# A change to a kernel

A Trainium2 kernel in raw Bass. Each change is traced through the code before it is run; then its result is given, and at the end why.

## The inputs

From the reference program:

~~~python
kernel_name = 'mk_vit_tower_cls_d2_tok_img1024_r4_f848ba'
~~~

The reference program's inputs, by name, type and shape:

~~~text
x: float32 [16, 3, 96, 96]
cls_tok: float32 [1, 1, 256]
L0_tok_W: float32 [256, 768]
L0_tok_b: float32 [256]
L0_tok_cls_token: float32 [1, 1, 256]
L0_tok_pos_embed: float32 [1, 37, 256]
L0_attn_Wq: float32 [256, 256]
L0_attn_Wk: float32 [256, 256]
L0_attn_Wv: float32 [256, 256]
L0_attn_Wo: float32 [256, 256]
L0_attn_lambda_q1: float32 [16]
L0_attn_lambda_k1: float32 [16]
L0_attn_lambda_q2: float32 [16]
L0_attn_lambda_k2: float32 [16]
L0_attn_ln_w: float32 [32]
L0_attn_ln_b: float32 [32]
L0_ffn_weight: float32 [256, 256]
L0_ffn_disha: float32 [64, 256]
L1_attn_q_proj: float32 [256, 256]
L1_attn_k_proj: float32 [256, 256]
L1_attn_v_proj: float32 [256, 256]
L1_attn_o_proj: float32 [256, 256]
L1_ffn_W_router: float32 [256, 4]
L1_ffn_W1: float32 [4, 256, 1024]
L1_ffn_b1: float32 [4, 1024]
L1_ffn_Wo: float32 [1024, 256]
L1_ffn_bo: float32 [256]
L1_ffn_ln_gamma: float32 [256]
L1_ffn_ln_beta: float32 [256]
~~~

## The kernel

This version passes the check below. Parts that the changes do not touch are left out, as marked.

~~~python
from contextlib import ExitStack
import math
import numpy as np
import concourse.bass as bass
from concourse import mybir
F32 = mybir.dt.float32
F32R = mybir.dt.float32r
BF16 = mybir.dt.bfloat16
ALU = mybir.AluOpType
ACT = mybir.ActivationFunctionType
AX = mybir.AxisListType.X
P = 128
B, CIN, IMG, PATCH = 16, 3, 96, 16
NP = IMG // PATCH
PD = CIN * PATCH * PATCH
S = NP * NP + 2
E = 256
EC = E // P
PC = PD // P
G = 2
GB = B // G
TT = 102
GT = 3
GN = GT * TT
NT = G * GT
N = G * GN
H0, D0 = 8, 16
H1, D1 = 16, 16
HC = H1 // EC
KT = 3
KC = -(-H1 // KT)
KR = KT * S
VW = D1 + 1
NX = 4
FF = 1024
FC = FF // P
PAIRS = B // 2
HALF = 64
LAMBDA_INIT = 0.8 - 0.6 * math.exp(-0.3 * 12)
RMS_EPS, LN_EPS, LN_EPS_OUT = 1e-8, 1e-5, 1e-12
SCALE0 = 1.0 / D0 ** 0.25
SCALE1 = 1.0 / D1 ** 0.5
MASKED = -1e30
NORMS = 5
NV = 4
ROWS = 3 + NP * NP + 1
PAIR_EARLY = {NT: 0, NT + 1: 1}
KEYS_EARLY = {(NT - 1, 0): (0, (0, 1, 2)), (NT - 1, 1): (0, (3, 4, 5)), (NT - 1, 2): (0, (6, 7)),
              (NT - 1, 3): (1, (0, 1, 2)), (NT - 1, 4): (1, (3, 4, 5, 6, 7))}
QK_LATE = {0: (2, 3), 1: (0,), 2: (1,)}
def route_steps(slot):
    return [(i, slot - 2 * i) for i in reversed(range(GT)) if 0 <= slot - 2 * i < 4]
def pair_routes(p, half):
    return route_steps(2 * (p - PAIRS // G) + half) if p >= PAIRS // G else []
def tower_kernel(nc, patches, tok_w, rows, sel, wqkv, rope, lam, lnwb, wo0, wf, disha, wq1, wk1, wv1,
                 wo1, hmask, vmask, vones, causal, rowsel, ident_in, wr, w1, b1, low, wo2, tail, out):
    with ExitStack() as ctx:
        def sb(name, shape, dt=F32):
            return ctx.enter_context(nc.sbuf_tensor(name, shape, dt))
        def sem(name):
            return ctx.enter_context(nc.semaphore(name))
        bank = [ctx.enter_context(nc.psum_tensor(f"bank{i}", [P, 512], F32)) for i in range(8)]
# ... lines 63 to 103 left out
        hT = pool_b[:, :].rearrange("p (c n) -> p c n", c=FC)
        patches_sb = pool_b[:, 0:PC * N].rearrange("p (t c n) -> p t c n", t=NT, c=PC)
        ms = sb("ms", [P, 2, 2, H0])
        x3 = sb("x3", [P, 2, 2, EC, KT, S])
# ... lines 108 to 119 left out
        def sb_early(name, shape, dt=F32):
            return early.enter_context(nc.sbuf_tensor(name, shape, dt))
        tok_w_sb = sb_early("tok_w_sb", [P, PC, E])
        rows_sb = sb_early("rows_sb", [ROWS, E])
        sel_sb = sb_early("sel_sb", [ROWS, N])
        wqkv_sb = sb_early("wqkv_sb", [P, EC, 3 * E])
        rope_sb = sb_early("rope_sb", [P, NT, 2, D0])
        wo0_sb = sb_early("wo0_sb", [P, EC, E])
        wf_sb = sb_early("wf_sb", [P, EC, E])
        disha_sb = sb_early("disha_sb", [P, E])
        xT0 = sb_early("xT0", [P, EC, TT])
        xTf = sb_early("xTf", [P, EC, TT])
        km0 = sb_early("km0", [P, EC * GB * HC * S])
        prod = sb_early("prod", [P, 2, H0, H0, D0])
        prodv = prod[:, :, :, :, :].rearrange("p a n m d -> p (a n m d)").rearrange(
            "p (n e m) -> p n e m", n=H0, m=H0)
        qk = sb_early("qk", [P, 2 * E])
        qk_c = sb_early("qk_c", [P, 2 * E])
        qk_s = sb_early("qk_s", [P, 2 * E])
        v0 = sb_early("v0", [P, 2, E])
        s0 = sb_early("s0", [P, 2, H0, H0])
        small = sb_early("small", [P, 4, 2, H0])
        amix = sb_early("amix", [P, H0, H0])
        att = sb_early("att", [P, E])
        attsq = sb_early("attsq", [P, E])
        attn_n = sb_early("attn_n", [P, E])
        aT = sb_early("aT", [P, EC, TT])
        km = [b[:, 0:EC * GB * HC * S].rearrange("p (c b h k) -> p c b h k", c=EC, b=GB, h=HC)
              for b in (km0, pool_b)]
        early.close()
        xm_hi = sb("xm_hi", [P, EC, NX, N], F32R)
        xm_lo = sb("xm_lo", [P, EC, NX, N], F32R)
        w_hi = sb("w_hi", [P, 2, EC * NX, P], F32R)
        w_lo = sb("w_lo", [P, 2, EC * NX, P], F32R)
        x3_hi = sb("x3_hi", [P, 2, EC, TT], F32R)
        x3_lo = sb("x3_lo", [P, 2, EC, TT])
        xbo = sb("xbo", [P, 2, E])
        hb = sb("hb", [P, 2, E])
        y = sb("y", [P, 2, E])
        yo = sb("yo", [P, 2, E])
        d_patch = [sem(f"d_patch{t}") for t in range(NT)]
        d_tok, d_rows, d_sel = sem("d_tok"), sem("d_rows"), sem("d_sel")
        d_id, d_qkv, d_rope, d_small, d_w0, d_l1 = (
            sem("d_id"), sem("d_qkv"), sem("d_rope"), sem("d_small"), sem("d_w0"), sem("d_l1"))
        d_w1, d_tail = sem("d_w1"), sem("d_tail")
        d_out = [sem("d_out0"), sem("d_out1")]
        s_setup = sem("s_setup")
        dve_setup = sem("dve_setup")
        s_lam = sem("s_lam")
        s_lame = sem("s_lame")
        s_v = sem("s_v")
        s_p = sem("s_p")
        proj_done, h_ready = sem("proj_done"), sem("h_ready")
        var_ready = [sem(f"var_ready{k}") for k in range(NORMS)]
        rstd_ready = [sem(f"rstd_ready{k}") for k in range(NORMS)]
        xn_ready = [sem(f"xn_ready{k}") for k in range(NORMS)]
        turned = [sem(f"turned{k}") for k in range(5)]
        copied = [sem(f"copied{k}") for k in range(5)]
        qkv_done, qkv_copied = sem("qkv_done"), sem("qkv_copied")
        rope_s_ready, rope_ready, prod1_ready = sem("rope_s_ready"), sem("rope_ready"), sem("prod1_ready")
        prodv_mine = sem("prodv_mine")
        s0_ready, p0_ready = sem("s0_ready"), sem("p0_ready")
        amix_ready, prodv_ready = sem("amix_ready"), sem("prodv_ready")
        att_ready, sq_ready, ms_ready, rms_ready = sem("att_ready"), sem("sq_ready"), sem("ms_ready"), sem("rms_ready")
        attn_ready = sem("attn_ready")
        wo_done, wo_added = sem("wo_done"), sem("wo_added")
        ffn_done, ffn_added = sem("ffn_done"), sem("ffn_added")
        wo1_done, wo1_added = sem("wo1_done"), sem("wo1_added")
        qk1_done, qk1_copied = sem("qk1_done"), sem("qk1_copied")
        x3_ready = sem("x3_ready")
        v1_done, v1_copied = sem("v1_done"), sem("v1_copied")
        s1_done, s1_sub, p1_ready = sem("s1_done"), sem("s1_sub"), sem("p1_ready")
        pt_done, pt_copied_a, pt_copied_v = sem("pt_done"), sem("pt_copied_a"), sem("pt_copied_v")
        pv_done, pv_copied, on_ready = sem("pv_done"), sem("pv_copied"), sem("on_ready")
        ot_done, ot_copied = sem("ot_done"), sem("ot_copied")
        logit_done, oh_ready, ohb_done = sem("logit_done"), sem("oh_ready"), sem("ohb_done")
        xm_ready, ohT_copied = sem("xm_ready"), sem("ohT_copied")
        w_hi_ready, w_lo_ready, b1_ready = sem("w_hi_ready"), sem("w_lo_ready"), sem("b1_ready")
        x3_split = sem("x3_split")
        ff_done, ff_ready, y_done = sem("ff_done"), sem("ff_ready"), sem("y_done")
        xbo_ready, hb_ready, yo_ready, y_taken = sem("xbo_ready"), sem("hb_ready"), sem("yo_ready"), sem("y_taken")
        def tile_cols(t):
            return slice(t * TT, (t + 1) * TT)
        def pair_cols(p, i):
            b = 2 * p + i
            at = (b // GB) * GN + (b % GB) * S
            return slice(at, at + S)
        block = ctx.enter_context(nc.Block())
        @block.sync
        def _(sp):
            sp.dma_start(tok_w_sb[:], tok_w).then_inc(d_tok, 16)
            sp.dma_start(patches_sb[:, 0], patches[:, 0]).then_inc(d_patch[0], 16)
            sp.dma_start(rows_sb[:], rows).then_inc(d_rows, 16)
            sp.dma_start(sel_sb[:], sel).then_inc(d_sel, 16)
            sp.dma_start(ident[:], ident_in).then_inc(d_id, 16)
            sp.dma_start(wqkv_sb[:], wqkv).then_inc(d_qkv, 16)
            sp.dma_start(rope_sb[0:TT], rope).then_inc(d_rope, 16)
            for dst, src in ((lam_sb, lam), (lnwb_sb, lnwb), (hmask_sb, hmask), (vmask_sb, vmask),
                             (causal_f, causal), (rowsel_f, rowsel), (disha_sb, disha)):
                sp.dma_start(dst[:], src).then_inc(d_small, 16)
            sp.dma_start(wo0_sb[:], wo0).then_inc(d_w0, 16)
            sp.dma_start(wf_sb[:], wf).then_inc(d_w0, 16)
            for t in range(1, NT):
                sp.dma_start(patches_sb[:, t], patches[:, t]).then_inc(d_patch[t], 16)
            for dst, src in ((wq1_sb, wq1), (wk1_sb, wk1), (wv1_sb, wv1), (wo1_sb, wo1), (vb, vones),
                             (wr_sb, wr), (b1_sb, b1), (low_sb, low)):
                sp.dma_start(dst[:], src).then_inc(d_l1, 16)
            sp.dma_start(w1_sb[:], w1).then_inc(d_w1, 16)
            sp.dma_start(wo2_sb[:], wo2).then_inc(d_w1, 16)
            sp.dma_start(tail_sb[:], tail).then_inc(d_tail, 16)
            for t in range(NT):
                sp.wait_ge(yo_ready, t + 1)
                sp.dma_start(out[tile_cols(t), :], yo[0:TT, t % 2, :]).then_inc(d_out[t % 2], 16)
            sp.wait_ge(d_out[0], 16 * (NT // 2))
            sp.wait_ge(d_out[1], 16 * (NT // 2))
        @block.tensor
        def _(pe):
            mm = nc.tensor.matmul
            def turn(k, t, src, psum, rows_=TT):
                for c in range(EC):
                    last = nc.tensor.transpose(psum[:, c * P:c * P + rows_], src[0:rows_, c * P:(c + 1) * P],
                                               ident[0:rows_, 0:rows_])
                last.then_inc(turned[k], 1)
            def project(t):
                pe.wait_ge(d_patch[t], 16)
                if t:
                    pe.wait_ge(h_ready, t)
                for c in range(PC):
                    mm(bank[2][0:TT, 0:E], patches_sb[:, t, c, :], tok_w_sb[:, c, :],
                       start=(c == 0), stop=False)
                mm(bank[2][0:TT, 0:E], sel_sb[:, tile_cols(t)], rows_sb[:, :],
                   start=False, stop=True).then_inc(proj_done, 1)
            def to_qkv(t):
                pe.wait_ge(xn_ready[0], t + 1)
                if t:
                    pe.wait_ge(copied[0], t)
                turn(0, t, xn[:, t, :], bank[4])
                pe.wait_ge(copied[0], t + 1)
                if t:
                    pe.wait_ge(qkv_copied, 2 * t)
                for c in range(EC):
                    last = mm(bank[0][0:TT, :], xT0[:, c, :], wqkv_sb[:, c, 0:2 * E],
                              start=(c == 0), stop=(c == EC - 1))
                last.then_inc(qkv_done, 1)
                for c in range(EC):
                    last = mm(bank[1][0:TT, 0:E], xT0[:, c, :], wqkv_sb[:, c, 2 * E:3 * E],
                              start=(c == 0), stop=(c == EC - 1))
                last.then_inc(qkv_done, 1)
            def to_wo(t):
                pe.wait_ge(attn_ready, t + 1)
                if t:
                    pe.wait_ge(copied[2], t)
                turn(1, t, attn_n, bank[5])
                pe.wait_ge(copied[1], t + 1)
                if t:
                    pe.wait_ge(ffn_added, t)
                else:
                    pe.wait_ge(d_w0, 32)
                    pe.wait_ge(s_setup, 1)
                for c in range(EC):
                    last = mm(bank[3][0:TT, 0:E], aT[:, c, :], wo0_sb[:, c, :], start=(c == 0), stop=(c == EC - 1))
                last.then_inc(wo_done, 1)
            def to_ffn(t):
                pe.wait_ge(xn_ready[1], t + 1)
                turn(2, t, xn[:, t, :], bank[5])
                pe.wait_ge(copied[2], t + 1)
                pe.wait_ge(wo_added, t + 1)
                for c in range(EC):
                    last = mm(bank[3][0:TT, 0:E], xTf[:, c, :], wf_sb[:, c, :], start=(c == 0), stop=(c == EC - 1))
                last.then_inc(ffn_done, 1)
            def to_second(t):
                pe.wait_ge(xn_ready[2], t + 1)
                if t:
                    pe.wait_ge(copied[3], t)
                turn(3, t, xn[:, t, :], bank[6])
            def qk_unit(g, i, o):
                w, c_out = (wq1_sb, i) if i < EC else (wk1_sb, i - EC)
                if g and i == EC:
                    pe.wait_ge(copied[3], NT)
                if g and i < EC:
                    pe.wait_ge(qk1_copied, 2 * EC + i + 1)
                for c in range(EC):
                    last = mm(o[:, 0:GN], w[:, c, c_out * P:(c_out + 1) * P],
                              x1T[:, c, g * GN:(g + 1) * GN], start=(c == 0), stop=(c == EC - 1))
                last.then_inc(qk1_done, 1)
            def values(p):
                pe.wait_ge(x3_ready, p + 1)
                if p:
                    pe.wait_ge(v1_copied, p)
                for i in range(2):
                    for c in range(EC):
                        last = mm(bank[7][0:KR, i * E:(i + 1) * E],
                                  x3[:, p % 2, i, c, :, :].rearrange("p j k -> p (j k)"), wv1_sb[:, c, :],
                                  start=(c == 0), stop=(c == EC - 1))
                last.then_inc(v1_done, 1)
            def scores(p):
                g = 2 * p // GB
                pe.wait_ge(qk1_copied, 2 * EC * (g + 1))
                if p:
                    pe.wait_ge(s1_sub, p)
                for c in range(EC):
                    o = bank[c][:, 0:HC * S]
                    mm(o, rowsel_sb[:, :], causal_sb[:, :].unsqueeze(1).to_broadcast([S, HC, S]),
                       start=True, stop=False, skip_group_check=True)
                    for i in range(2):
                        b = (2 * p + i) % GB
                        last = mm(bank[c][HALF * i:HALF * i + S, 0:HC * S], qT[:, g, c, b * S:(b + 1) * S],
                                  km[g][:, c, b, :, :], start=False, stop=(i == 1), skip_group_check=True)
                last.then_inc(s1_done, 1)
            def turn_probs(p):
                pe.wait_ge(p1_ready, p + 1)
                if p:
                    pe.wait_ge(pv_copied, p)
                else:
                    pe.wait_ge(ffn_added, NT)
                pf = prob[:, p % 2, :, :, :].rearrange("p c h k -> p (c h k)")
                for c in range(KC):
                    r = KR if c < KC - 1 else S
                    last = nc.tensor.transpose(bank[2 + c // 4][0:r, (c % 4) * P:(c % 4 + 1) * P],
                                               pf[:, c * KR:c * KR + r], ident[:, :])
                last.then_inc(pt_done, 1)
            def mix_values(p):
                pe.wait_ge(pt_copied_a, p + 1)
                pe.wait_ge(pt_copied_v, p + 1)
                pe.wait_ge(v1_copied, p + 1)
                for c in range(KC):
                    r, w = (KR, KT * VW) if c < KC - 1 else (S, VW)
                    at = (c % 4) * 2 * KT * VW
                    o = bank[2 + c // 4][0:HALF + S, at:at + 2 * KT * VW].rearrange("p (i w) -> p i w", i=2)
                    last = mm(o[:, :, 0:w], pT[0:r, p % 2, c, 0:HALF + S],
                              vb[0:r, p % 2, c, :, :, :].rearrange("p i j w -> p i (j w)")[:, :, 0:w],
                              start=True, stop=True)
                last.then_inc(pv_done, 1)
            def turn_mixed(p):
                pe.wait_ge(on_ready, p + 1)
                if p:
                    pe.wait_ge(ot_copied, p)
                for c in range(EC):
                    last = nc.tensor.transpose(bank[4][:, c * P:(c + 1) * P], on[:, p % 2, c * P:(c + 1) * P],
                                               ident[:, :])
                last.then_inc(ot_done, 1)
            def route(t, step_):
                if step_ == 0:
                    if t % GT == 0:
                        pe.wait_ge(ot_copied, (t // GT + 1) * PAIRS // G)
                        pe.wait_ge(qk1_copied, 2 * EC * G)
                    if t:
                        pe.wait_ge(copied[4], t)
                    for c in range(EC):
                        last = mm(bank[5][0:TT, 0:E], aT1[:, c, tile_cols(t)], wo1_sb[:, c, :],
                                  start=(c == 0), stop=(c == EC - 1))
                    last.then_inc(wo1_done, 1)
                elif step_ == 1:
                    pe.wait_ge(xn_ready[3], t + 1)
                    turn(4, t, xn[:, t, :], bank[5])
                elif step_ == 2:
                    pe.wait_ge(copied[4], t + 1)
                    if t:
                        pe.wait_ge(xm_ready, t)
                        pe.wait_ge(ohT_copied, t)
                    for c in range(EC):
                        last = mm(bank[6][0:TT, 0:NX], x3T[:, c, tile_cols(t)], wr_sb[:, c, :],
                                  start=(c == 0), stop=(c == EC - 1))
                    last.then_inc(logit_done, 1)
                else:
                    pe.wait_ge(oh_ready, t + 1)
                    for e in range(NX):
                        mm(bank[6][:, e * TT:(e + 1) * TT], oh[0:TT, t % 2, 0, e:e + 1].to_broadcast([TT, P]),
                           identb[0:TT, 0:TT], start=True, stop=True)
                    mm(bank[6][0:2 * NX, NX * TT:NX * TT + TT],
                       oh[0:TT, t % 2, :, :].rearrange("p a x -> p (a x)"), identb[0:TT, 0:TT],
                       start=True, stop=True).then_inc(ohb_done, 1)
            for s_, n in ((d_tok, 16), (d_rows, 16), (d_sel, 16)):
                pe.wait_ge(s_, n)
            project(0)
            project(1)
            pe.wait_ge(d_id, 16)
            pe.wait_ge(d_qkv, 16)
            for t in range(-1, NT + 2):
                if t in PAIR_EARLY:
                    scores(PAIR_EARLY[t])
                    values(PAIR_EARLY[t])
                if 1 <= t <= NT:
                    to_wo(t - 1)
                if t >= 2:
                    to_second(t - 2)
                if t == NT - 1:
                    pe.wait_ge(qkv_copied, 2 * NT)
                    qk_unit(0, EC + 1, bank[4])
                    qk_unit(0, 1, bank[0])
                if t + 1 < NT:
                    to_qkv(t + 1)
                if 2 <= t + 2 < NT:
                    project(t + 2)
                if 1 <= t <= NT:
                    to_ffn(t - 1)
                if t == NT - 2:
                    pe.wait_ge(d_l1, 16 * 8)
                    pe.wait_ge(copied[3], GT)
                    qk_unit(0, EC, bank[7])
                    qk_unit(0, 0, bank[2])
            for p in range(PAIRS):
                ahead = 1 <= p < PAIRS - 1
                if ahead:
                    scores(p + 1)
                for i, step_ in pair_routes(p - 1, 1):
                    route(i, step_)
                turn_probs(p)
                if ahead:
                    values(p + 1)
                for i in QK_LATE.get(p, ()):
                    qk_unit(1, i, bank[5 + i % 2])
                if p:
                    turn_mixed(p - 1)
                for i, step_ in pair_routes(p, 0):
                    route(i, step_)
                mix_values(p)
            turn_mixed(PAIRS - 1)
            for i, step_ in pair_routes(PAIRS - 1, 1):
                route(i, step_)
            route(GT, 0)
            pe.wait_ge(d_w1, 32)
            def experts(g, f):
                n = g * FC + f
                cols = slice(g * GN, (g + 1) * GN)
                if f == 0:
                    pe.wait_ge(xm_ready, GT * (g + 1))
                    pe.wait_ge(ohT_copied, GT * (g + 1))
                if n >= 2:
                    pe.wait_ge(ff_ready, n - 1)
                if n == 0:
                    pe.wait_ge(b1_ready, 1)
                o = bank[n % 2][:, 0:GN]
                mm(o, b1_parts[:, f * P:(f + 1) * P], ohT[:, cols], start=True, stop=False)
                for w, x in ((w_hi, xm_hi), (w_hi, xm_lo), (w_lo, xm_hi)):
                    if w is w_hi:
                        pe.wait_ge(w_hi_ready, n + 1)
                    else:
                        pe.wait_ge(w_lo_ready, n + 1)
                    for e in range(NX):
                        for c in range(EC):
                            last = mm(o, w[:, n % 2, c * NX + e, :], x[:, c, e, cols], start=False,
                                      stop=(w is w_lo and e == NX - 1 and c == EC - 1))
                last.then_inc(ff_done, 1)
            def down(t):
                pe.wait_ge(ff_ready, FC * (t // GT + 1))
                if t >= 2:
                    pe.wait_ge(y_taken, t - 1)
                for f in range(FC):
                    last = mm(bank[2 + t % 2][0:TT, 0:E], hT[:, f, tile_cols(t)], wo2_sb[:, f, :],
                              start=(f == 0), stop=(f == FC - 1))
                last.then_inc(y_done, 1)
            for f in range(FC):
                experts(0, f)
                for i, step_ in route_steps(f + 1):
                    route(GT + i, step_)
            for f in range(FC):
                experts(1, f)
                if f % 2 and f // 2 < GT:
                    down(f // 2)
            for t in range(GT, NT):
                down(t)
        @block.scalar
        def _(act):
            fn = nc.scalar.activation
            def turn_out(k, t, psum, dst, **affine):
                act.wait_ge(turned[k], t + 1)
                fn(dst, psum[:, 0:EC * P].rearrange("p (c n) -> p c n", c=EC)[:, :, 0:TT],
                   ACT.Identity if affine else ACT.Copy, **affine).then_inc(copied[k], 1)
            def h_copy(t):
                act.wait_ge(proj_done, t + 1)
                fn(h[0:TT, t, :], bank[2][0:TT, 0:E], ACT.Copy).then_inc(h_ready, 1)
            def squares(t):
                act.wait_ge(att_ready, t + 1)
                fn(attsq[0:TT, :], att[0:TT, :], ACT.Square).then_inc(sq_ready, 1)
            def qkv_out(t):
                act.wait_ge(qkv_done, 2 * t + 1)
                if t >= 1:
                    act.wait_ge(rope_ready, t)
                if t >= 2:
                    act.wait_ge(prodv_ready, t - 1)
                    act.wait_ge(att_ready, t - 1)
                fn(qk[0:TT, :], bank[0][0:TT, :], ACT.Copy).then_inc(qkv_copied, 1)
                if t:
                    squares(t - 1)
                act.wait_ge(qkv_done, 2 * t + 2)
                fn(v0[0:TT, t % 2, :], bank[1][0:TT, 0:E], ACT.Copy).then_inc(qkv_copied, 1)
            def exps(t):
                act.wait_ge(s0_ready, t + 1)
                fn(s0[0:TT], s0[0:TT], ACT.Exp, scale=SCALE0).then_inc(p0_ready, 1)
            def queries_out(g, c, psum, n):
                act.wait_ge(qk1_done, n)
                fn(qT[:, g, c, :], psum[:, 0:GN], ACT.Copy).then_inc(qk1_copied, 1)
            def keys_out(g, c, psum, n, heads=range(HC)):
                act.wait_ge(qk1_done, n)
                src = psum[:, 0:GB * S].rearrange("p (b k) -> p b k", b=GB)
                for j in heads:
                    last = fn(km[g][:, c, :, j, :], src, ACT.Copy, scale=hmask_sb[:, j:j + 1])
                if HC - 1 in heads:
                    last.then_inc(qk1_copied, 1)
            def keys_early(t, place):
                if (t, place) in KEYS_EARLY:
                    c, heads = KEYS_EARLY[t, place]
                    keys_out(0, c, bank[(7, 4)[c]], (1, 3)[c], heads)
            def probs(p):
                act.wait_ge(s1_sub, p + 1)
                x = prob[:, p % 2, :, :, :]
                fn(x, x, ACT.Exp, scale=SCALE1).then_inc(p1_ready, 1)
            def probs_out(p):
                act.wait_ge(pt_done, p + 1)
                if p >= 2:
                    act.wait_ge(pv_done, p - 1)
                fn(pT[:, p % 2, 0:4, :], bank[2][0:KR, :].rearrange("p (c n) -> p c n", c=4),
                   ACT.Copy).then_inc(pt_copied_a, 1)
            def mixed_out(p):
                act.wait_ge(pv_done, p + 1)
                if p >= 2:
                    act.wait_ge(on_ready, p - 1)
                for i in range(2):
                    rows_ = slice(HALF * i, HALF * i + S)
                    o = bank[2][rows_, 0:8 * KT * VW].rearrange("p (c i w) -> p c i w", c=4, i=2)
                    fn(oc[rows_, p % 2, 0:4 * KT, :].rearrange("p (c j) w -> p c (j w)", c=4), o[:, :, i, :], ACT.Copy)
                    at = i * KT * VW
                    fn(oc[rows_, p % 2, 4 * KT:5 * KT, :].rearrange("p j w -> p (j w)"),
                       bank[3][rows_, at:at + KT * VW], ACT.Copy)
                    at += 2 * KT * VW
                    last = fn(oc[rows_, p % 2, 5 * KT, :], bank[3][rows_, at:at + VW], ACT.Copy)
                last.then_inc(pv_copied, 1)
            def mixed_turned(p):
                act.wait_ge(ot_done, p + 1)
                at = pair_cols(p, 0).start
                fn(aT1[:, :, at:at + 2 * S].rearrange("p c (i n) -> p c i n", i=2),
                   bank[4][:, 0:EC * P].rearrange("p (c i n) -> p c i n", c=EC, i=2)[:, :, :, 0:S],
                   ACT.Copy).then_inc(ot_copied, 1)
            def route(t, step_):
                if step_ == 1:
                    turn_out(4, t, bank[5], x3T[:, :, tile_cols(t)])
                elif step_ == 3:
                    act.wait_ge(ohb_done, t + 1)
                    fn(ohT[:, tile_cols(t)], bank[6][0:2 * NX, NX * TT:NX * TT + TT], ACT.Copy).then_inc(ohT_copied, 1)
            def weights_up(n):
                if n >= 2:
                    act.wait_ge(ff_done, n - 1)
                f = n % FC
                fn(w_hi[:, n % 2, :, :], w1_sb[:, :, :, f * P:(f + 1) * P].rearrange("p c x n -> p (c x) n"),
                   ACT.Copy).then_inc(w_hi_ready, 1)
            h_copy(0)
            h_copy(1)
            for t in range(-1, NT + 2):
                if 1 <= t <= NT:
                    if t == 1:
                        act.wait_ge(dve_setup, 1)
                    turn_out(1, t - 1, bank[5], aT[:, :, :], scale=lnwb_s[:, 0:1], bias=lnwb_s[:, 1:2])
                keys_early(t, 0)
                if 0 <= t < NT:
                    exps(t)
                keys_early(t, 1)
                if t >= 2:
                    turn_out(3, t - 2, bank[6], x1T[:, :, tile_cols(t - 2)])
                keys_early(t, 2)
                if t in PAIR_EARLY:
                    probs(PAIR_EARLY[t])
                if t + 1 < NT:
                    turn_out(0, t + 1, bank[4], xT0[:, :, :])
                    qkv_out(t + 1)
                if t == -1:
                    act.wait_ge(s_lam, 1)
                    fn(lam_e[:, :], lam_e[:, :], ACT.Exp).then_inc(s_lame, 1)
                if t == NT - 1:
                    squares(t)
                keys_early(t, 3)
                if 2 <= t + 2 < NT:
                    h_copy(t + 2)
                if 1 <= t <= NT:
                    turn_out(2, t - 1, bank[5], xTf[:, :, :])
                keys_early(t, 4)
                if t == NT - 2:
                    queries_out(0, 0, bank[2], 2)
                elif t == NT - 1:
                    queries_out(0, 1, bank[0], 2 * EC)
            for p in range(PAIRS):
                for i, step_ in pair_routes(p - 1, 1):
                    route(i, step_)
                probs_out(p)
                if 1 <= p < PAIRS - 1:
                    probs(p + 1)
                if p < EC:
                    keys_out(1, p, bank[5 + p], 2 * EC + p + 1, range(HC // 2))
                if p:
                    mixed_turned(p - 1)
                for i, step_ in pair_routes(p, 0):
                    route(i, step_)
                mixed_out(p)
                if p < EC:
                    keys_out(1, p, bank[5 + p], 2 * EC + p + 1, range(HC // 2, HC))
                if 1 <= p <= EC:
                    queries_out(1, p - 1, bank[4 + p], 3 * EC + p)
            act.wait_ge(d_w1, 32)
            weights_up(0)
            mixed_turned(PAIRS - 1)
            for i, step_ in pair_routes(PAIRS - 1, 1):
                route(i, step_)
            def experts(g, f):
                n = g * FC + f
                act.wait_ge(ff_done, n + 1)
                fn(hT[:, f, g * GN:(g + 1) * GN], bank[n % 2][:, 0:GN], ACT.Gelu).then_inc(ff_ready, 1)
            for f in range(FC):
                weights_up(f + 1)
                experts(0, f)
                for i, step_ in route_steps(f + 1):
                    route(GT + i, step_)
            for f in range(FC):
                if f + 1 < FC:
                    weights_up(FC + f + 1)
                experts(1, f)
        @block.vector
        def _(dve):
            tt, ts, red = nc.vector.tensor_tensor, nc.vector.tensor_scalar, nc.vector.tensor_reduce
            count = [0]
            r = slice(0, TT)
            def mark(ins):
                count[0] += 1
                ins.then_inc(s_v, 1)
                return count[0]
            def need(n):
                dve.wait_ge(s_v, n)
            def step(ins):
                need(mark(ins))
            def moments_1(k, t, src):
                return mark(nc.vector.bn_stats(stats[r, k, t, :], src))
            def moments_2(k, t, n):
                need(n)
                return mark(nc.vector.bn_aggr(mean[r, k, t, :], stats[r, k, t, :]))
            def moments_3(k, t, n, eps):
                need(n)
                ts(vare[r, k, t, :], mean[r, k, t, 1:2], eps, None, ALU.add).then_inc(var_ready[k], 1)
            def moments(k, t, src, eps):
                moments_3(k, t, moments_2(k, t, moments_1(k, t, src)), eps)
            def normed(k, t, src, dst):
                dve.wait_ge(rstd_ready[k], t + 1)
                ts(dst, src, mean[r, k, t, 0:1], rstd[r, k, t, :], ALU.subtract, ALU.mult).then_inc(xn_ready[k], 1)
            def prepare():
                dve.wait_ge(d_small, 16 * 7)
                step(tt(lam_p[:], lam_sb[:, :, 0, :], lam_sb[:, :, 1, :], ALU.mult))
                red(lam_e[:, :], lam_p[:], AX, ALU.add).then_inc(s_lam, 1)
                step(ts(lnwb_s[:, :], lnwb_sb[:, :], 1.0 - LAMBDA_INIT, None, ALU.mult))
                dve.wait_ge(s_lame, 1)
                step(tt(neg_lam[:], lam_e[:, 1:2], lam_e[:, 0:1], ALU.subtract))
                step(ts(neg_lam[:], neg_lam[:], -LAMBDA_INIT, None, ALU.add))
                nc.vector.memset(oc[:], 1.0).then_inc(dve_setup, 1)
            def halves(x):
                return x.rearrange("p (n a d) -> p n a d", n=H0, a=2)
            q, k_ = halves(qk_c[r, 0:E]), halves(qk_c[r, E:2 * E])
            av = att[r, :].rearrange("p (n e) -> p n e", n=H0)
            mx, sm, rc = (small[r, i] for i in range(3))
            def added(k, t, done, psum, gone):
                dve.wait_ge(done, t + 1)
                tt(h[r, t, :], h[r, t, :], psum[r, 0:E], ALU.add).then_inc(gone, 1)
                dve.wait_ge(gone, t + 1)
                moments(k, t, h[r, t, :], LN_EPS)
            def softmax_in(p):
                dve.wait_ge(s1_done, p + 1)
                if p >= 2:
                    dve.wait_ge(pt_done, p - 1)
                for c in range(EC):
                    sc = bank[c][:, 0:HC * S].rearrange("p (h k) -> p h k", h=HC)
                    m = smx[:, p % 2, c, :]
                    step(red(m, sc, AX, ALU.max))
                    last = tt(prob[:, p % 2, c], sc, m.unsqueeze(2).to_broadcast([P, HC, S]), ALU.subtract)
                last.then_inc(s1_sub, 1)
            def values(p):
                dve.wait_ge(v1_done, p + 1)
                if p >= 2:
                    dve.wait_ge(pv_done, p - 1)
                nf = KC - 1
                for i in range(2):
                    src = bank[7][0:KR, i * E:i * E + nf * KT * D1].rearrange("p (c j e) -> p c j e", c=nf, j=KT)
                    tt(vb[:, p % 2, 0:nf, i, :, 0:D1], src, vmask_sb[:, :, :].unsqueeze(1).to_broadcast([KR, nf, KT, D1]),
                       ALU.mult)
                    last = nc.vector.tensor_copy(vb[0:S, p % 2, nf, i, 0, 0:D1],
                                                 bank[7][0:S, i * E + nf * KT * D1:(i + 1) * E])
                last.then_inc(v1_copied, 1)
            def attend(t):
                here, before, after = 0 <= t < NT, 1 <= t <= NT, t + 1 < NT
                if here:
                    step(tt(prod[r, 0], q[:, :, 0, :].unsqueeze(2).to_broadcast([TT, H0, H0, D0]),
                            k_[:, :, 0, :].unsqueeze(1).to_broadcast([TT, H0, H0, D0]), ALU.mult))
                    summed = mark(red(s0[r, 0], prod[r, 0], AX, ALU.add))
                if t >= 2:
                    dve.wait_ge(ffn_done, t - 1)
                    tt(h[r, t - 2, :], h[r, t - 2, :], bank[3][r, 0:E], ALU.add).then_inc(ffn_added, 1)
                if before:
                    dve.wait_ge(rms_ready, t)
                    tt(attn_n[r, :].rearrange("p (n e) -> p n e", n=H0), av,
                       ms[r, (t - 1) % 2, 1, :].unsqueeze(2).to_broadcast([TT, H0, 2 * D0]),
                       ALU.mult).then_inc(attn_ready, 1)
                if after:
                    dve.wait_ge(h_ready, t + 2)
                    m = moments_1(0, t + 1, h[r, t + 1, :])
                if t >= 2:
# ... lines 720 to 792 left out
            def probs_out(p):
                dve.wait_ge(pt_done, p + 1)
                nc.vector.tensor_copy(pT[:, p % 2, 4, :], bank[3][0:KR, 0:P])
                nc.vector.tensor_copy(pT[0:S, p % 2, 5, :], bank[3][0:S, P:2 * P]).then_inc(pt_copied_v, 1)
            def mixed(p):
                dve.wait_ge(pv_copied, p + 1)
                if p >= 2:
                    dve.wait_ge(ot_done, p - 1)
                if p:
                    dve.wait_ge(on_ready, p)
                step(nc.vector.reciprocal(orc[:, :], oc[:, p % 2, :, D1]))
                tt(on[:, p % 2, :].rearrange("p (h e) -> p h e", h=H1), oc[:, p % 2, :, 0:D1],
                   orc[:, :].unsqueeze(2).to_broadcast([P, H1, D1]), ALU.mult).then_inc(on_ready, 1)
            def route(t, step_):
# ... lines 807 to 810 left out
                elif step_ == 2:
# ... lines 812 to 818 left out
                    dve.wait_ge(oh_ready, t + 1)
                else:
                    dve.wait_ge(ohT_copied, t + 1)
                    dve.wait_ge(x3_split, t + 1)
                    for x, src in ((xm_hi, x3_hi[:].bitcast(F32)), (xm_lo, x3_lo)):
                        for c in range(EC):
                            last = tt(x[:, c, :, tile_cols(t)],
                                      bank[6][:, 0:NX * TT].rearrange("p (x n) -> p x n", x=NX),
                                      src[:, t % 2, c, :].unsqueeze(1).to_broadcast([P, NX, TT]), ALU.mult)
                    last.then_inc(xm_ready, 1)
            def bias_parts():
                step(nc.vector.tensor_copy(b1_parts[:, :], b1_sb[:, :]))
                step(ts(b1_sb[:, :], b1_sb[:, :], low_sb[:, 0:1], None, ALU.mult))
                nc.vector.scalar_tensor_tensor(out=b1_parts[:, :], in0=b1_parts[:, :].bitcast(F32),
                                               scalar=low_sb[:, 1:2], in1=b1_sb[:, :],
                                               op0=ALU.mult, op1=ALU.add).then_inc(b1_ready, 1)
            def weights_low(n):
                dve.wait_ge(w_hi_ready, n + 1)
                f = n % FC
                tt(w_lo[:, n % 2, :, :], w1_sb[:, :, :, f * P:(f + 1) * P].rearrange("p c x n -> p (c x) n"),
                   w_hi[:, n % 2, :, :].bitcast(F32), ALU.subtract).then_inc(w_lo_ready, 1)
# ... lines 840 to 894 left out
        def _(pool):
# ... lines 896 to 908 left out
            def power(k, t):
                pool.wait_ge(var_ready[k], t + 1)
                tt(rstd[r, k, t, :], vare[r, k, t, :], expo[r, 0:1], ALU.pow).then_inc(rstd_ready[k], 1)
            q = qk_c[r, 0:E].rearrange("p (n a d) -> p n a d", n=H0, a=2)
            k_ = qk_c[r, E:2 * E].rearrange("p (n a d) -> p n a d", n=H0, a=2)
            def products(t):
                pool.wait_ge(rope_ready, t + 1)
                tt(prod[r, 1], q[:, :, 1, :].unsqueeze(2).to_broadcast([TT, H0, H0, D0]),
                   k_[:, :, 1, :].unsqueeze(1).to_broadcast([TT, H0, H0, D0]), ALU.mult).then_inc(prod1_ready, 1)
            def value_products(t):
                pool.wait_ge(amix_ready, t + 1)
                nv = H0 - NV
                tt(prodv[r, NV:H0], amix[r, NV:H0].unsqueeze(2).to_broadcast([TT, nv, 2 * D0, H0]),
                   v0[r, t % 2, :].rearrange("p (m e) -> p e m", m=H0).unsqueeze(1).to_broadcast([TT, nv, 2 * D0, H0]),
                   ALU.mult).then_inc(prodv_ready, 1)
            def rotary(t):
                pool.wait_ge(qkv_copied, 2 * t + 1)
                if t == 0:
                    pool.wait_ge(d_rope, 16)
                else:
                    pool.wait_ge(rope_ready, t)
                half = D0 // 2
# ... lines 931 to 936 left out
            def rms_power(t):
                pool.wait_ge(ms_ready, t + 1)
                tt(ms[r, t % 2, 1, :], ms[r, t % 2, 0, :], expo[r, 0:H0], ALU.pow).then_inc(rms_ready, 1)
            def repeat(p):
                if p % (PAIRS // G) == 0:
                    pool.wait_ge(copied[3], GT * (2 * p // PAIRS + 1))
                if p >= 2:
                    pool.wait_ge(v1_done, p - 1)
                for i in range(2):
                    for c in range(EC):
                        last = nc.gpsimd.tensor_copy(
                            x3[:, p % 2, i, c],
                            x1T[:, c, pair_cols(p, i)].unsqueeze(1).to_broadcast([P, KT, S]))
                last.then_inc(x3_ready, 1)
            def route(t, step_):
                if step_ == 0:
                    power(3, t)
                elif step_ == 1:
                    pool.wait_ge(copied[4], t + 1)
                    if t >= 2:
                        pool.wait_ge(xm_ready, t - 1)
                    nc.gpsimd.tensor_copy(x3_hi[:, t % 2], x3T[:, :, tile_cols(t)]).then_inc(s_p, 1)
                    pool.wait_ge(s_p, t + 2)
                    tt(x3_lo[:, t % 2], x3T[:, :, tile_cols(t)], x3_hi[:, t % 2].bitcast(F32),
                       ALU.subtract).then_inc(x3_split, 1)
            for t in range(-1, NT + 2):
# ... lines 963 to 986 left out
            def residual(t):
                pool.wait_ge(xn_ready[3], t + 1)
                if t >= 2:
                    pool.wait_ge(yo_ready, t - 1)
                tt(xbo[r, t % 2, :], xn[r, t, :], bo_sb[r, :], ALU.add).then_inc(xbo_ready, 1)
                tt(hb[r, t % 2, :], h[r, t, :], beta_sb[r, :], ALU.add).then_inc(hb_ready, 1)
# ... lines 993 to 1001 left out
def rope_tables():
    inv = (1.0 / np.float32(10000.0) ** (np.arange(0, D0, 2, dtype=np.float32) / np.float32(D0))).astype(np.float32)
    slot = np.arange(N) % GN
    pos = (slot % S).astype(np.float32)
    f = pos[:, None] * inv[None, :]
    cos, sin = np.cos(f), np.sin(f)
    t = np.stack([np.concatenate([cos, cos], 1), np.concatenate([-sin, sin], 1)], 1).astype(np.float32)
    return np.ascontiguousarray(t.reshape(NT, TT, 2, D0).transpose(1, 0, 2, 3))
def kernel(x, cls_tok, L0_tok_W, L0_tok_b, L0_tok_cls_token, L0_tok_pos_embed, L0_attn_Wq, L0_attn_Wk,
# ... lines 1011 to 1016 left out
    a = np.asarray
    def chunks(w):
        w = a(w)
        return np.ascontiguousarray(w.reshape(w.shape[0] // P, P, w.shape[1]).transpose(1, 0, 2))
    def tiled(v, reps):
        return np.concatenate([a(v)] * reps, axis=0)
    pt = a(x).reshape(B, CIN, NP, PATCH, NP, PATCH).transpose(0, 2, 4, 1, 3, 5).reshape(B, NP * NP, PD)
    slots = np.zeros((G, GN, PD), np.float32)
    for b in range(B):
        at = (b % GB) * S
        slots[b // GB, at + 2:at + S] = pt[b]
    patches = np.ascontiguousarray(slots.reshape(NT, TT, PC, P).transpose(3, 0, 2, 1))
    sel = np.zeros((ROWS, N), np.float32)
    for g in range(G):
# ... lines 1031 to 1036 left out
    order = np.arange(E).reshape(2 * H0, D0 // 2, 2).transpose(0, 2, 1).reshape(E)
    wqkv = chunks(np.concatenate([a(L0_attn_Wq)[:, order], a(L0_attn_Wk)[:, order], a(L0_attn_Wv)], 1))
    lam = np.stack([a(L0_attn_lambda_q1), a(L0_attn_lambda_k1), a(L0_attn_lambda_q2), a(L0_attn_lambda_k2)])
    lam = np.ascontiguousarray(np.broadcast_to(lam.reshape(1, 2, 2, D0), (P, 2, 2, D0)))
# ... lines 1041 to 1055 left out
    arrays = {
        "patches": patches, "tok_w": chunks(a(L0_tok_W).T), "rows": rows, "sel": sel, "wqkv": wqkv,
        "rope": rope_tables(), "lam": lam, "lnwb": lnwb, "wo0": chunks(L0_attn_Wo),
        "wf": chunks(a(L0_ffn_weight).T), "disha": tiled(L0_ffn_disha, 2), "wq1": chunks(a(L1_attn_q_proj).T),
        "wk1": chunks(a(L1_attn_k_proj).T), "wv1": chunks(a(L1_attn_v_proj).T),
        "wo1": chunks(a(L1_attn_o_proj).T), "hmask": hmask, "vmask": vmask, "vones": vones,
        "causal": causal, "rowsel": rowsel, "ident": np.eye(P, dtype=np.float32), "wr": chunks(L1_ffn_W_router),
        "w1": w1, "b1": tiled(L1_ffn_b1, 2), "low": low, "wo2": chunks(L1_ffn_Wo), "tail": tail,
    }
    nc = bacc.Bacc("TRN2", target_bir_lowering=False, num_devices=1)
    named, args = {}, []
    for name, v in arrays.items():
        v = np.ascontiguousarray(v)
        named[f"in_{name}"] = v
        args.append(nc.dram_tensor(f"in_{name}", v.shape, mybir.dt.from_np(v.dtype), kind="ExternalInput").ap())
    args.append(nc.dram_tensor("out_0", (N, E), F32, kind="ExternalOutput").ap())
# ... lines 1072 to 1076 left out
~~~

## The check

Each version is built for the chip and then run in the instruction-level simulator with its race detector on. The run must end, and the outputs must be finite and agree with the reference within bounds. A version can fail by a data race, a semaphore race, a deadlock, NaN or inf, wrong values, a read of memory that it has not written, or a refusal by the build. The simulator fills memory that was never written with NaN and refuses most reads of bytes that still belong to an earlier tile.

## Change 1, to the kernel above

~~~diff
--- before.py
+++ after.py
@@ -240,15 +240,16 @@
                     last = nc.tensor.transpose(psum[:, c * P:c * P + rows_], src[0:rows_, c * P:(c + 1) * P],
                                                ident[0:rows_, 0:rows_])
                 last.then_inc(turned[k], 1)
-            def project(t):
-                pe.wait_ge(d_patch[t], 16)
-                if t:
-                    pe.wait_ge(h_ready, t)
-                for c in range(PC):
-                    mm(bank[2][0:TT, 0:E], patches_sb[:, t, c, :], tok_w_sb[:, c, :],
-                       start=(c == 0), stop=False)
-                mm(bank[2][0:TT, 0:E], sel_sb[:, tile_cols(t)], rows_sb[:, :],
-                   start=False, stop=True).then_inc(proj_done, 1)
+            def project(t, chunks):
+                if chunks[0] == 0:
+                    pe.wait_ge(d_patch[t], 16)
+                    if t:
+                        pe.wait_ge(h_ready, t)
+                for c in chunks:
+                    mm(bank[2][0:TT, 0:E], patches_sb[:, t, c, :], tok_w_sb[:, c, :], start=(c == 0), stop=False)
+                if chunks[-1] == PC - 1:
+                    mm(bank[2][0:TT, 0:E], sel_sb[:, tile_cols(t)], rows_sb[:, :],
+                       start=False, stop=True).then_inc(proj_done, 1)
             def to_qkv(t):
                 pe.wait_ge(xn_ready[0], t + 1)
                 if t:
@@ -282,6 +283,8 @@
             def to_ffn(t):
                 pe.wait_ge(xn_ready[1], t + 1)
                 turn(2, t, xn[:, t, :], bank[5])
+                if t + 3 < NT:
+                    project(t + 3, range(0, 2))
                 pe.wait_ge(copied[2], t + 1)
                 pe.wait_ge(wo_added, t + 1)
                 for c in range(EC):
@@ -391,8 +394,8 @@
                        start=True, stop=True).then_inc(ohb_done, 1)
             for s_, n in ((d_tok, 16), (d_rows, 16), (d_sel, 16)):
                 pe.wait_ge(s_, n)
-            project(0)
-            project(1)
+            project(0, range(PC))
+            project(1, range(PC))
             pe.wait_ge(d_id, 16)
             pe.wait_ge(d_qkv, 16)
             for t in range(-1, NT + 2):
@@ -409,10 +412,10 @@
                     qk_unit(0, 1, bank[0])
                 if t + 1 < NT:
                     to_qkv(t + 1)
-                if 2 <= t + 2 < NT:
-                    project(t + 2)
                 if 1 <= t <= NT:
                     to_ffn(t - 1)
+                if 2 <= t + 2 < NT:
+                    project(t + 2, range(2 if t else 0, PC))
                 if t == NT - 2:
                     pe.wait_ge(d_l1, 16 * 8)
                     pe.wait_ge(copied[3], GT)
~~~

### Trace

1. The hunks in order.
   - Hunk 1: `project(t)` becomes `project(t, chunks)`. The waits on `d_patch[t]` and `h_ready` run only when `chunks[0] == 0`. The closing `sel_sb`/`rows_sb` matmul with its `proj_done` increment runs only when `chunks[-1] == PC - 1`. Target: `bank[2][0:TT, 0:E]`.
   - Hunk 2: `to_ffn(t)` issues `project(t + 3, range(0, 2))` after `turn(2, ...)` on bank 5 and before the waits on `copied[2]` and `wo_added`.
   - Hunk 3: the two opening calls pass `range(PC)`.
   - Hunk 4: in the main loop, `project(t + 2, ...)` moves from before `to_ffn(t - 1)` to after it. It starts at chunk 2 unless t is 0.

2. Constants: PD = 3·16·16 = 768, so PC = 6. G = 2 and GT = 3, so NT = 6. The opening calls use `range(6)`: the first element is 0 and the last is 5, so both guarded parts run. `project(0)` and `project(1)` issue the same waits, seven matmuls and one increment as before, and `proj_done` reaches 2.

3. Chunk coverage for each tile. At loop t = -1, t + 2 = 1 fails `2 <= t + 2`. At t = 0, `to_ffn` is not called (`1 <= t` fails), and `range(2 if t else 0, PC)` is `range(0, 6)`, so tile 2 is projected whole. At t = 1, `to_ffn(0)` issues tile 3 chunks 0 and 1, then the loop issues chunks 2 to 5. At t = 2, `to_ffn(1)` opens tile 4. At t = 3, `to_ffn(2)` opens tile 5. At t = 4, `to_ffn(3)` has 3 + 3 = 6, not below NT, and the loop has t + 2 = 6, also outside. Every tile gets chunks 0 to 5 exactly once.

4. Is the split accumulation group broken in bank 2? Between chunk 1 and chunk 2 of tile 3, the tensor queue holds the FFN matmuls `mm(bank[3][0:TT, 0:E], xTf...)`. Those use `start=(c == 0)` on bank 3. The Trainium skill's PSUM page says that a first matmul clears the written bits over its own 2 KiB bank on the quadrants written, and only that bank. Bank 2's bits stay set, so chunk 2 with `start=False` adds onto chunks 0 and 1. The sum is intact if the queue gets there.

5. Can chunk 0 of tile 3 overwrite bank 2 while it is still being read? The guard `pe.wait_ge(h_ready, t)` with t = 3 needs three `h_copy` completions, tiles 0, 1 and 2. The increment is attached to the copy itself: `fn(h[0:TT, t, :], bank[2][0:TT, 0:E], ACT.Copy).then_inc(h_ready, 1)`. The previous contents are therefore out. Chunks 2 to 5 skip the wait, but `h_copy(3)` cannot read before `proj_done` is 4, so no reader is active. The guard closes that question.

6. Operands of the early chunks: `patches_sb[:, 3, 0:2, :]` is guarded by `pe.wait_ge(d_patch[t], 16)`, in the half with `chunks[0] == 0`. `tok_w_sb` was waited on through `d_tok` before the first projection. Nothing unwritten is read.

7. Now the new position of the `proj_done` increment. Its consumer is `h_copy(t)` on the scalar queue: `act.wait_ge(proj_done, t + 1)`. In the scalar main loop the order in one trip is:
   - `turn_out(0, t + 1, ...)` and `qkv_out(t + 1)`,
   - `if 2 <= t + 2 < NT: h_copy(t + 2)`,
   - `if 1 <= t <= NT: turn_out(2, t - 1, bank[5], xTf[:, :, :])`.
   No hunk touches this list. Does the tensor queue now need something that stands behind `h_copy(t + 2)`?

8. Trip t = 0. Tensor: `to_qkv(1)`, no `to_ffn`, then `project(2, range(0, 6))`. It waits for `h_ready` 2, supplied by `h_copy(0)` and `h_copy(1)` before the scalar loop. It raises `proj_done` to 3. Scalar: `h_copy(2)` waits for `proj_done` 3, which is met, and raises `h_ready` to 3. No cycle in this trip.

9. Trip t = 1 on the tensor queue: `to_wo(0)`, `to_qkv(2)`, then `to_ffn(0)`. Within `to_ffn(0)`: the wait for `xn_ready[1]` 1, `turn(2, 0, ...)` raising `turned[2]` to 1, then `project(3, range(0, 2))`. That call waits for `d_patch[3]` and `h_ready` 3, both obtainable, and issues two matmuls. `chunks[-1]` is 1, not 5, so `proj_done` stays at 3. Next comes `pe.wait_ge(copied[2], t + 1)`, that is `copied[2] >= 1`.

10. Who raises `copied[2]`? `turn_out(k, t, ...)` ends in `.then_inc(copied[k], 1)`, and k = 2 occurs only in `turn_out(2, t - 1, bank[5], xTf[:, :, :])` of the scalar loop. The first one is in trip t = 1. Ahead of it in the same trip stands `h_copy(3)`, with `act.wait_ge(proj_done, 4)`.

11. Who raises `proj_done` to 4? Only the closing matmul in `project`, reached for tile 3 by `project(3, range(2, 6))`. In the tensor queue that call now stands after all of `to_ffn(0)`, hence after its wait for `copied[2] >= 1`. The Trainium skill's PSUM page calls ScalarE queues strict FIFO and says TensorE matmuls start and complete in program order. Its TensorE page limits the reorder to pulling LDWEIGHTS ahead, so the later matmul cannot overtake the queue's blocked wait.

12. The cycle in values: tensor is at `copied[2] >= 1` with `copied[2]` = 0, and its next `proj_done` increment lies behind that wait. Scalar is at `proj_done >= 4` with `proj_done` = 3, and its first `copied[2]` increment lies behind that wait. Could an engine outside the pair break it? Neither semaphore has another incrementer in the printed code. The left-out vector lines (attend, finish, route) consume projections through `h_ready` in `dve.wait_ge(h_ready, t + 2)`, and the layout of these two queues is fully printed. In the old order `project(t + 2)` came before `to_ffn(t - 1)`, matching `h_copy(t + 2)` before `turn_out(2, t - 1)`; the change reversed only the tensor side.

13. Remaining places: trips t = 2 and t = 3 have the same shape (`proj_done` 5 against `copied[2]` 2, then 6 against 3) but are never reached. Trips from t = 4 on have no projection. All new operands are the old slices, so no legality question arises.

14. Weighing: coverage, accumulation and bank 2 reuse hold. The circular wait in trip t = 1 depends on no timing, so it occurs on every schedule, and nothing earlier in the changed code produces a race. The forecast is a hang, with the tensor engine stopped in `to_ffn(0)` and the scalar engine in `h_copy(3)`.

Verdict before the run: it deadlocks (chance of passing: 2 in 100).

### Result

The version deadlocked.

~~~text
DeadlockException: Deadlock detected!
simulate(): machine quiescent with 22 timeline(s) still parked — deadlock:
  core 0 I-1301: parked on SemWait { wait: SyncWait { sync_type: semaphore, id: 125, ant_name: Some("proj_done"), wait_mode: sem_ge_imm, wait_value: Some(4), wait_reg: None }, receive_overhead_ns: 8 }
  core 0 I-175: parked on SemWait { wait: SyncWait { sync_type: semaphore, id: 149, ant_name: Some("copied2"), wait_mode: sem_ge_imm, wait_value: Some(1), wait_reg: None }, receive_overhead_ns: 12 }
  core 0 I-1771: parked on SemWait { wait: SyncWait { sync_type: semaphore, id: 169, ant_name: Some("ffn_done"), wait_mode: sem_ge_imm, wait_value: Some(1), wait_reg: None }, receive_overhead_ns: 7 }
[cut]
~~~

## Trying a fix

Step 12 found this cycle: I-1301 waits for `proj_done` 4, I-175 for `copied2` 1; I-1771, at `ffn_done` 1, follows from it (the message is cut). Scalar must copy `xTf` before `h_copy(t + 2)`; this keeps the split projection, and one swap serves every trip.

~~~diff
--- before.py
+++ after.py
@@ -592,8 +592,8 @@
                     squares(t)
                 keys_early(t, 3)
+                if 1 <= t <= NT:
+                    turn_out(2, t - 1, bank[5], xTf[:, :, :])
                 if 2 <= t + 2 < NT:
                     h_copy(t + 2)
-                if 1 <= t <= NT:
-                    turn_out(2, t - 1, bank[5], xTf[:, :, :])
                 keys_early(t, 4)
                 if t == NT - 2:
~~~

`turned[2]` rises before tensor waits for `copied[2]`, so `turn_out(2, t - 1)` can run, and `h_copy(t + 2)` then follows the closing matmul. The risk is the later `h_ready`. For t >= 2, `attend(t)` first waits for `ffn_done` t - 1, behind which only the rest of tile t + 1 remains to be projected; at t = 1, trip 0 supplies it. Bank 2 stays guarded by `h_ready`. Left-out vector lines leave a small doubt. Chance of passing: 93 in 100.

The patched version passed the check.

The run confirms that the swap cures the deadlock with the split projection kept; it was not run on a chip, and no hunk was tested alone. “Scalar must copy `xTf` before `h_copy(t + 2)`” holds only while tensor puts the closing matmul of tile `t + 2`, with its `proj_done` increment, behind its wait for `copied[2]`. The swap adds no order that tensor did not already impose. It gives up nothing of the change. No other printed place needs mending.

## Why change 1 failed

The rule comes from the code: two in-order queues hang when each waits for an increment that stands only behind the other's wait. A chip would hang too: the Trainium skill's PSUM page gives ScalarE a strict FIFO and TensorE matmuls in program order, and its TensorE page confines reordering to LDWEIGHTS (not run).

The trace in hindsight. Steps 9 to 11 and the cycle in step 12 decided it and hold. One detail in step 12 is wrong: it counts `dve.wait_ge(h_ready, t + 2)` among the left-out vector lines, but that line is printed in `attend`. The finding does not depend on it. The patched version keeps the split group in bank 2 and passes, which supports steps 4 to 6 in the simulator only.

To carry over. When a change moves the call that carries a semaphore increment past a wait on the same queue, check that the instruction satisfying that wait does not stand, on its own queue or through further queues, behind a wait for the moved increment.
